# A change to a kernel

A Trainium2 kernel in raw Bass. Each change is traced through the code before it is run; then its result is given, and at the end why.

## The inputs

From the reference program:

~~~python
kernel_name = 'mk_adaln_ffn_d1_seqx_r8_a8d7c8'
~~~

The reference program's inputs, by name, type and shape:

~~~text
x: float32 [8, 128, 512]
itok_B_0_7: int32 [8]
L0_cond_W: float32 [512, 512]
L0_cond_Wr: float32 [8, 512]
L0_cond_A: float32 [8, 16, 512]
L0_cond_B: float32 [8, 512, 16]
L0_ffn_W_base: float32 [512, 512]
L0_ffn_b_base: float32 [512]
L0_ffn_W_router: float32 [8, 512]
L0_ffn_A: float32 [8, 16, 512]
L0_ffn_B: float32 [8, 512, 16]
~~~

## The kernel

This version passes the check below.

~~~python
import concourse.bass as bass
from concourse import mybir
from contextlib import ExitStack
P = 128
D = 512
KC = D // P
E = 8
R = 16
ER = E * R
NB = 8
TOKENS = NB * P
HALVES = 2
HT = TOKENS // HALVES
TILES = HT // P
SM = ER + E
CW = 2 * SM + D
M2W = SM + D
RA = M2W // 2
RB = M2W - RA
S1W = D + ER
NS = S1W // P
LANG_BIAS = 5.0
WARMUPS = 9
def adaln_ffn(nc: bass.Bass, s1_d, xt_d, m1_d, m2b_d, b2_d, bias_d, ids_d, out_d):
    f32, f32r = mybir.dt.float32, mybir.dt.float32r
    i32, u32 = mybir.dt.int32, mybir.dt.uint32
    ALU = mybir.AluOpType
    ACT = mybir.ActivationFunctionType
    with ExitStack() as ctx:
        def sb(name, shape, dt):
            return ctx.enter_context(nc.sbuf_tensor(name, shape, dt))
        def sem(name):
            return ctx.enter_context(nc.semaphore(name))
        s1 = sb("s1", [P, KC, S1W + RA], f32)
        m2b = sb("m2b", [P, KC, RB], f32)
        m1 = sb("m1", [P, KC, SM], f32)
        b2 = sb("b2", [P, D], f32)
        xt = sb("xt", [P, HALVES, KC, HT], f32)
        bias = sb("bias", [P, KC], f32)
        ids = sb("ids", [P, NB], i32)
        s1_h, s1_l = sb("s1_h", [P, KC, S1W + RA], f32r), sb("s1_l", [P, KC, S1W + RA], f32r)
        m2b_h, m2b_l = sb("m2b_h", [P, KC, RB], f32r), sb("m2b_l", [P, KC, RB], f32r)
        b2_h, b2_l = sb("b2_h", [P, D], f32r), sb("b2_l", [P, D], f32r)
        xt_h, xt_l = sb("xt_h", [P, HALVES, KC, HT], f32r), sb("xt_l", [P, HALVES, KC, HT], f32r)
        cw_h, cw_l = sb("cw_h", [P, NS, CW], f32r), sb("cw_l", [P, NS, CW], f32r)
        gt_h, gt_l = sb("gt_h", [P, 2, HALVES, HT], f32r), sb("gt_l", [P, 2, HALVES, HT], f32r)
        ident = sb("ident", [P, P], f32)
        warm = sb("warm", [P, HT], f32r)
        iota_i = sb("iota_i", [P, E], i32)
        iota = sb("iota", [P, E], f32)
        lang = sb("lang", [P, NB, E], f32)
        logit = sb("logit", [P, TILES, E], f32)
        top = sb("top", [P, TILES, E], f32)
        place = sb("place", [P, TILES, E], u32)
        diff = sb("diff", [P, TILES], f32)
        expd = sb("expd", [P, TILES], f32)
        den = sb("den", [P, TILES], f32)
        pair = sb("pair", [P, TILES, 2], f32)
        hot = sb("hot", [P, TILES, 2, E], f32)
        hotw = sb("hotw", [P, TILES, 2, E], f32)
        gate = sb("gate", [P, TILES, E], f32)
        gated = sb("gated", [P, TILES, ER], f32)
        result = sb("result", [P, KC, HALVES, HT], f32)
        ps = ctx.enter_context(nc.psum_tensor("ps", [P, 8, 512], f32))
        BANK_B = (5, 6, 7, 0, 1)
        BANK_SMALL = 2
        BANK_Z = (6, 7, 0, 1)
        BANK_T = (BANK_Z[3], BANK_SMALL)
        small = ps[:, BANK_SMALL:BANK_SMALL + TILES, :]
        in_s1 = [sem(f"in_s1_{k}") for k in range(KC)]
        in_m2b, in_m1, in_b2 = sem("in_m2b"), sem("in_m1"), sem("in_b2")
        in_bias, in_ids = sem("in_bias"), sem("in_ids")
        in_x = [sem(f"in_x_{h}") for h in range(HALVES)]
        warm_set = sem("warm_set")
        ident_set = sem("ident_set")
        iota_set = sem("iota_set")
        s1_hi, s1_lo = sem("s1_hi"), sem("s1_lo")
        m2b_hi, m2b_lo = sem("m2b_hi"), sem("m2b_lo")
        m1_hi, m1_lo = sem("m1_hi"), sem("m1_lo")
        b2_hi, b2_lo = sem("b2_hi"), sem("b2_lo")
        x_hi, x_lo = sem("x_hi"), sem("x_lo")
        a_done, b_done = sem("a_done"), sem("b_done")
        a_hi, a_lo = sem("a_hi"), sem("a_lo")
        b_hi, b_lo = sem("b_hi"), sem("b_lo")
        small1_done = sem("small1_done")
        small2_done = sem("small2_done")
        exp_in, exp_out = sem("exp_in"), sem("exp_out")
        gated_done = sem("gated_done")
        t_done = sem("t_done")
        t_hi, t_lo = sem("t_hi"), sem("t_lo")
        z_done = sem("z_done")
        z_out = sem("z_out")
        stored = sem("stored")
        dve_step = sem("dve_step")
        block = ctx.enter_context(nc.Block())
        @block.sync
        def _(sp):
            for k in range(KC):
                sp.dma_start(s1[:, k, :], s1_d[k]).then_inc(in_s1[k], 16)
            sp.dma_start(m2b[:], m2b_d).then_inc(in_m2b, 16)
            sp.dma_start(m1[:], m1_d).then_inc(in_m1, 16)
            for h in range(HALVES):
                sp.dma_start(xt[:, h], xt_d[h]).then_inc(in_x[h], 16)
                if h == 0:
                    sp.dma_start(ids[:], ids_d).then_inc(in_ids, 16)
            sp.dma_start(b2[:], b2_d).then_inc(in_b2, 16)
            sp.dma_start(bias[:], bias_d).then_inc(in_bias, 16)
            for n in range(HALVES * KC):
                h, j = n // KC, n % KC
                sp.wait_ge(z_out, n + 1)
                sp.dma_start(out_d[h, j], result[:, j, h, :]).then_inc(stored, 16)
            sp.wait_ge(stored, 16 * HALVES * KC)
        @block.gpsimd
        def _(pool):
            nc.gpsimd.memset(ident[:], 0.0).then_inc(ident_set, 1)
            nc.gpsimd.iota(iota_i[:], [[1, E]], base=0, channel_multiplier=0).then_inc(iota_set, 1)
            pool.wait_ge(ident_set, 1)
            nc.gpsimd.affine_select(out=ident[:], in_=ident[:], compare_op=ALU.not_equal, fill=1.0, base=0,
                                    pattern=[[-1, P]], channel_multiplier=1).then_inc(ident_set, 1)
        @block.scalar
        def _(act):
            def hi_x(h, k):
                if k == 0:
                    act.wait_ge(in_x[h], 16)
                nc.scalar.copy(xt_h[:, h, k, :], xt[:, h, k, :]).then_inc(x_hi, 1)
            def hi_round_b(d):
                act.wait_ge(b_done, d + 1)
                nc.scalar.copy(cw_h[:, d, SM + RA:], ps[:, BANK_B[d], 0:RB]).then_inc(b_hi, 1)
            def exponential(n):
                act.wait_ge(exp_in, n + 1)
                nc.scalar.activation(expd[:], diff[:], ACT.Exp).then_inc(exp_out, 1)
            def hi_gated(n, h, layer):
                act.wait_ge(t_done, n + 1)
                nc.scalar.copy(gt_h[:, layer, h, :], ps[:, BANK_T[layer], :]).then_inc(t_hi, 1)
            for k in range(KC):
                act.wait_ge(in_s1[k], 16)
                nc.scalar.copy(s1_h[:, k, :], s1[:, k, :]).then_inc(s1_hi, 1)
            act.wait_ge(in_m2b, 16)
            nc.scalar.copy(m2b_h[:], m2b[:]).then_inc(m2b_hi, 1)
            for d in range(NS):
                act.wait_ge(a_done, d + 1)
                nc.scalar.copy(cw_h[:, d, SM:SM + RA], ps[:, d, 0:RA]).then_inc(a_hi, 1)
            act.wait_ge(in_m1, 16)
            nc.scalar.copy(cw_h[:, 0:KC, 0:SM], m1[:]).then_inc(m1_hi, 1)
            for k in range(KC):
                hi_x(0, k)
                hi_round_b(k)
            hi_round_b(KC)
            for k in range(KC):
                hi_x(1, k)
            act.wait_ge(in_b2, 16)
            nc.scalar.copy(b2_h[:], b2[:]).then_inc(b2_hi, 1)
            n = 0
            for h in range(HALVES):
                for layer in range(2):
                    exponential(n)
                    hi_gated(n, h, layer)
                    n += 1
        @block.vector
        def _(dve):
            steps = [0]
            def then(instruction):
                steps[0] += 1
                instruction.then_inc(dve_step, 1)
                dve.wait_ge(dve_step, steps[0])
            def lo(out, whole, hi):
                return nc.vector.tensor_tensor(out, whole, hi.bitcast(f32), ALU.subtract)
            def lo_x(h, k):
                if k == 0:
                    dve.wait_ge(in_x[h], 16)
                dve.wait_ge(x_hi, KC * h + k + 1)
                lo(xt_l[:, h, k, :], xt[:, h, k, :], xt_h[:, h, k, :]).then_inc(x_lo, 1)
            def lo_round_b(d):
                dve.wait_ge(b_done, d + 1)
                dve.wait_ge(b_hi, d + 1)
                lo(cw_l[:, d, SM + RA:], ps[:, BANK_B[d], 0:RB], cw_h[:, d, SM + RA:]).then_inc(b_lo, 1)
            def gates(n, h, layer):
                c = SM * layer
                if layer == 0:
                    dve.wait_ge(small1_done, TILES * (h + 1))
                    then(nc.vector.scalar_tensor_tensor(logit[:], lang[:, TILES * h:TILES * (h + 1), :], LANG_BIAS,
                                                        small[:, :, c + ER:c + SM], ALU.mult, ALU.add))
                else:
                    dve.wait_ge(small2_done, TILES * (h + 1))
                    then(nc.vector.tensor_copy(logit[:], small[:, :, c + ER:c + SM]))
                for i in range(TILES):
                    last = nc.vector.max(top[:, i, :], logit[:, i, :])
                    if i < TILES - 1:
                        last.then_inc(dve_step, 1)
                        steps[0] += 1
                then(last)
                nc.vector.tensor_tensor(diff[:], top[:, :, 1], top[:, :, 0], ALU.subtract).then_inc(exp_in, 1)
                for i in range(TILES):
                    last = nc.vector.max_index(place[:, i, :], top[:, i, :], logit[:, i, :])
                    if i < TILES - 1:
                        last.then_inc(dve_step, 1)
                        steps[0] += 1
                then(last)
                then(nc.vector.tensor_tensor(
                    hot[:], iota[:].unsqueeze(1).unsqueeze(1).to_broadcast([P, TILES, 2, E]),
                    place[:, :, 0:2].unsqueeze(3).to_broadcast([P, TILES, 2, E]), ALU.is_equal))
                dve.wait_ge(exp_out, n + 1)
                then(nc.vector.tensor_scalar(den[:], expd[:], 0.5, 0.5, ALU.mult, ALU.add))
                then(nc.vector.reciprocal(pair[:, :, 0], den[:]))
                then(nc.vector.tensor_tensor(pair[:, :, 1], pair[:, :, 0], expd[:], ALU.mult))
                then(nc.vector.tensor_tensor(hotw[:], hot[:], pair[:].unsqueeze(3).to_broadcast([P, TILES, 2, E]),
                                             ALU.mult))
                then(nc.vector.tensor_tensor(gate[:], hotw[:, :, 0, :], hotw[:, :, 1, :], ALU.add))
                if n:
                    dve.wait_ge(t_done, n)
                nc.vector.tensor_tensor(
                    gated[:].rearrange("p t (e r) -> p t e r", e=E),
                    small[:, :, c:c + ER].rearrange("p t (e r) -> p t e r", e=E),
                    gate[:].unsqueeze(3).to_broadcast([P, TILES, E, R]), ALU.mult).then_inc(gated_done, 1)
            def lo_gated(n, h, layer):
                dve.wait_ge(t_done, n + 1)
                dve.wait_ge(t_hi, n + 1)
                lo(gt_l[:, layer, h, :], ps[:, BANK_T[layer], :], gt_h[:, layer, h, :]).then_inc(t_lo, 1)
            def finish(h, j):
                dve.wait_ge(z_done, KC * h + j + 1)
                nc.vector.scalar_tensor_tensor(result[:, j, h, :], ps[:, BANK_Z[j], :], bias[:, j:j + 1],
                                               xt[:, h, j, :], ALU.add, ALU.add).then_inc(z_out, 1)
            nc.vector.memset(warm[:].bitcast(f32), 0.0).then_inc(warm_set, 1)
            for k in range(KC):
                dve.wait_ge(in_s1[k], 16)
                dve.wait_ge(s1_hi, k + 1)
                lo(s1_l[:, k, :], s1[:, k, :], s1_h[:, k, :]).then_inc(s1_lo, 1)
            dve.wait_ge(in_m2b, 16)
            dve.wait_ge(m2b_hi, 1)
            lo(m2b_l[:], m2b[:], m2b_h[:]).then_inc(m2b_lo, 1)
            for d in range(NS):
                dve.wait_ge(a_done, d + 1)
                dve.wait_ge(a_hi, d + 1)
                lo(cw_l[:, d, SM:SM + RA], ps[:, d, 0:RA], cw_h[:, d, SM:SM + RA]).then_inc(a_lo, 1)
            dve.wait_ge(in_m1, 16)
            dve.wait_ge(m1_hi, 1)
            lo(cw_l[:, 0:KC, 0:SM], m1[:], cw_h[:, 0:KC, 0:SM]).then_inc(m1_lo, 1)
            for k in range(KC):
                lo_x(0, k)
                lo_round_b(k)
            lo_round_b(KC)
            dve.wait_ge(iota_set, 1)
            then(nc.vector.tensor_copy(iota[:], iota_i[:]))
            dve.wait_ge(in_ids, 16)
            then(nc.vector.tensor_tensor(lang[:], ids[:].unsqueeze(2).to_broadcast([P, NB, E]),
                                         iota[:].unsqueeze(1).to_broadcast([P, NB, E]), ALU.is_equal))
            for k in range(KC):
                lo_x(1, k)
            dve.wait_ge(in_b2, 16)
            dve.wait_ge(b2_hi, 1)
            lo(b2_l[:], b2[:], b2_h[:]).then_inc(b2_lo, 1)
            gates(0, 0, 0)
            lo_gated(0, 0, 0)
            gates(1, 0, 1)
            lo_gated(1, 0, 1)
            dve.wait_ge(in_bias, 16)
            finish(0, 0)
            gates(2, 1, 0)
            for j in range(1, KC):
                finish(0, j)
            lo_gated(2, 1, 0)
            gates(3, 1, 1)
            lo_gated(3, 1, 1)
            for j in range(KC):
                finish(1, j)
        @block.tensor
        def _(pe):
            def product(out, lhs, rhs, start, stop, again=False):
                nc.tensor.matmul(out, lhs[0], rhs[0], start=start, stop=False, skip_group_check=again)
                nc.tensor.matmul(out, lhs[0], rhs[1], start=False, stop=False, skip_group_check=again)
                return nc.tensor.matmul(out, lhs[1], rhs[0], start=False, stop=stop, skip_group_check=again)
            def weight(k, d):
                return [t[:, k, d * P:(d + 1) * P] for t in (s1_h, s1_l)]
            def m2a(k):
                return [t[:, k, S1W:] for t in (s1_h, s1_l)]
            def small_sums(h, i):
                for k in range(KC):
                    if h == 0 and i == 0 or h == 1 and i == 1:
                        pe.wait_ge(x_lo, KC * h + k + 1)
                    last = product(ps[:, BANK_SMALL + i, 0:2 * SM],
                                   [t[:, h, k, i * P:(i + 1) * P] for t in (xt_h, xt_l)],
                                   [t[:, k, 0:2 * SM] for t in (cw_h, cw_l)], k == 0, k == KC - 1)
                last.then_inc(small1_done, 1)
            def z_part(h, j):
                for k in range(KC):
                    product(ps[:, BANK_Z[j], :],
                            [t[:, k, 2 * SM + j * P:2 * SM + (j + 1) * P] for t in (cw_h, cw_l)],
                            [t[:, h, k, :] for t in (xt_h, xt_l)], k == 0, False)
            def z_lora1(h, j):
                product(ps[:, BANK_Z[j], :],
                        [t[:, KC, 2 * SM + j * P:2 * SM + (j + 1) * P] for t in (cw_h, cw_l)],
                        [t[:, 0, h, :] for t in (gt_h, gt_l)], False, False)
            def z_lora2(h, j):
                product(ps[:, BANK_Z[j], :], [t[:, j * P:(j + 1) * P] for t in (b2_h, b2_l)],
                        [t[:, 1, h, :] for t in (gt_h, gt_l)], False, True).then_inc(z_done, 1)
            def transposes(n, layer):
                pe.wait_ge(gated_done, n + 1)
                for i in range(TILES):
                    last = nc.tensor.transpose(ps[:, BANK_T[layer], i * P:(i + 1) * P], gated[:, i, :], ident[:])
                last.then_inc(t_done, 1)
            def small_lora(n, h):
                pe.wait_ge(t_lo, n + 1)
                for i in range(TILES):
                    product(ps[:, BANK_SMALL + i, SM:2 * SM], [t[:, 0, h, i * P:(i + 1) * P] for t in (gt_h, gt_l)],
                            [t[:, KC, SM:2 * SM] for t in (cw_h, cw_l)], False, True, again=True).then_inc(small2_done, 1)
            pe.wait_ge(warm_set, 1)
            for _ in range(WARMUPS):
                nc.tensor.matmul(ps[:, BANK_B[2], :], warm[:, 0:P], warm[:], start=True, stop=True)
            for k in range(KC):
                pe.wait_ge(s1_hi, k + 1)
                if k < KC - 1:
                    for d in range(NS):
                        nc.tensor.matmul(ps[:, d, 0:RA], weight(k, d)[0], m2a(k)[0], start=k == 0, stop=False)
                    pe.wait_ge(s1_lo, k + 1)
                    for d in range(NS):
                        nc.tensor.matmul(ps[:, d, 0:RA], weight(k, d)[0], m2a(k)[1], start=False, stop=False)
                        nc.tensor.matmul(ps[:, d, 0:RA], weight(k, d)[1], m2a(k)[0], start=False, stop=False)
                else:
                    pe.wait_ge(s1_lo, k + 1)
                    for d in range(NS):
                        product(ps[:, d, 0:RA], weight(k, d), m2a(k), False, True).then_inc(a_done, 1)
            pe.wait_ge(m2b_lo, 1)
            for d in range(NS):
                if BANK_B[d] < NS:
                    pe.wait_ge(a_lo, BANK_B[d] + 1)
                for k in range(KC):
                    last = product(ps[:, BANK_B[d], 0:RB], weight(k, d), [t[:, k, :] for t in (m2b_h, m2b_l)],
                                   k == 0, k == KC - 1)
                last.then_inc(b_done, 1)
            pe.wait_ge(a_lo, NS)
            pe.wait_ge(m1_lo, 1)
            for i in range(TILES):
                if i == TILES - 1:
                    pe.wait_ge(b_lo, 1)
                small_sums(0, i)
            for h in range(HALVES):
                n = 2 * h
                if h == 0:
                    pe.wait_ge(b_lo, NS)
                for j in (0, 1):
                    if h == 1:
                        pe.wait_ge(z_out, j + 1)
                    z_part(h, j)
                if h == 0:
                    pe.wait_ge(ident_set, 2)
                else:
                    pe.wait_ge(z_out, KC)
                transposes(n, 0)
                z_part(h, 2)
                small_lora(n, h)
                z_part(h, 3)
                z_lora1(h, 0)
                z_lora1(h, 1)
                transposes(n + 1, 1)
                z_lora1(h, 2)
                z_lora1(h, 3)
                if h == 0:
                    for i in (1, 2, 3):
                        small_sums(1, i)
                    pe.wait_ge(t_lo, 2)
                    small_sums(1, 0)
                    pe.wait_ge(b2_lo, 1)
                pe.wait_ge(t_lo, n + 2)
                for j in range(KC):
                    z_lora2(h, j)
def kernel(x, itok_B_0_7, L0_cond_W, L0_cond_Wr, L0_cond_A, L0_cond_B, L0_ffn_W_base, L0_ffn_b_base, L0_ffn_W_router,
           L0_ffn_A, L0_ffn_B):
    import numpy as np
    import concourse.bacc as bacc
    from concourse.bass_utils import run_bass_kernel_spmd
    def chunks(a):
        return a.reshape(KC, P, a.shape[1]).transpose(1, 0, 2)
    f = np.asarray
    x, w1, w2 = f(x), f(L0_cond_W), f(L0_ffn_W_base)
    b1t = f(L0_cond_B).transpose(1, 0, 2).reshape(D, ER)
    a1t = f(L0_cond_A).reshape(ER, D).T
    a2t = f(L0_ffn_A).reshape(ER, D).T
    m2t = np.concatenate([a2t, f(L0_ffn_W_router).T, w2.T], axis=1)
    arrays = {
        "s1": np.concatenate([w1, b1t, m2t[:, :RA]], axis=1).reshape(KC, P, S1W + RA),
        "xt": x.reshape(HALVES, HT, KC, P).transpose(0, 3, 2, 1),
        "m1": chunks(np.concatenate([a1t, f(L0_cond_Wr).T], axis=1)),
        "m2b": chunks(m2t[:, RA:]),
        "b2": f(L0_ffn_B).transpose(0, 2, 1).reshape(ER, D),
        "bias": f(L0_ffn_b_base).reshape(KC, P).T,
        "ids": np.broadcast_to(f(itok_B_0_7), (P, NB)),
    }
    arrays = {f"in_{n}": np.ascontiguousarray(a) for n, a in arrays.items()}
    nc = bacc.Bacc("TRN2", target_bir_lowering=False, num_devices=1)
    args = [nc.dram_tensor(n, a.shape, mybir.dt.from_np(a.dtype), kind="ExternalInput").ap()
            for n, a in arrays.items()]
    out = nc.dram_tensor("out", (HALVES, KC, P, HT), mybir.dt.float32, kind="ExternalOutput").ap()
    adaln_ffn(nc, *args, out)
    r = run_bass_kernel_spmd(nc, [arrays], core_ids=[0])
    return f(r.results[0]["out"]).transpose(0, 3, 1, 2).reshape(NB, P, D)
~~~

## The check

Each version is built for the chip and then run in the instruction-level simulator with its race detector on. The run must end, and the outputs must be finite and agree with the reference within bounds. A version can fail by a data race, a semaphore race, a deadlock, NaN or inf, wrong values, a read of memory that it has not written, or a refusal by the build. The simulator fills memory that was never written with NaN and refuses most reads of bytes that still belong to an earlier tile.

## Change 1, to the kernel above

~~~diff
--- before.py
+++ after.py
@@ -19,8 +19,13 @@
 RB = M2W - RA
 S1W = D + ER
 NS = S1W // P
+S1_PIECES = [[(0, RA + 2 * P), (RA + 2 * P, RA + S1W)]] + [[(0, RA + S1W)]] * (KC - 1)
+S1_READY = [sum(len(p) for p in S1_PIECES[:k + 1]) for k in range(KC)]
+Q = HT // 2
+Z_PIECES = [(h, j, 0, HT) for h in range(HALVES) for j in range(KC)]
+Z_PIECES[-1:] = [(HALVES - 1, KC - 1, 0, Q), (HALVES - 1, KC - 1, Q, HT)]
 LANG_BIAS = 5.0
-WARMUPS = 9
+WARMUPS = 13
 def adaln_ffn(nc: bass.Bass, s1_d, xt_d, m1_d, m2b_d, b2_d, bias_d, ids_d, out_d):
     f32, f32r = mybir.dt.float32, mybir.dt.float32r
     i32, u32 = mybir.dt.int32, mybir.dt.uint32
@@ -45,7 +50,7 @@
         cw_h, cw_l = sb("cw_h", [P, NS, CW], f32r), sb("cw_l", [P, NS, CW], f32r)
         gt_h, gt_l = sb("gt_h", [P, 2, HALVES, HT], f32r), sb("gt_l", [P, 2, HALVES, HT], f32r)
         ident = sb("ident", [P, P], f32)
-        warm = sb("warm", [P, HT], f32r)
+        warm = sb("warm", [P, 2], f32r)
         iota_i = sb("iota_i", [P, E], i32)
         iota = sb("iota", [P, E], f32)
         lang = sb("lang", [P, NB, E], f32)
@@ -67,7 +72,7 @@
         BANK_Z = (6, 7, 0, 1)
         BANK_T = (BANK_Z[3], BANK_SMALL)
         small = ps[:, BANK_SMALL:BANK_SMALL + TILES, :]
-        in_s1 = [sem(f"in_s1_{k}") for k in range(KC)]
+        in_s1 = [[sem(f"in_s1_{k}_{i}") for i in range(len(S1_PIECES[k]))] for k in range(KC)]
         in_m2b, in_m1, in_b2 = sem("in_m2b"), sem("in_m1"), sem("in_b2")
         in_bias, in_ids = sem("in_bias"), sem("in_ids")
         in_x = [sem(f"in_x_{h}") for h in range(HALVES)]
@@ -96,7 +101,8 @@
         @block.sync
         def _(sp):
             for k in range(KC):
-                sp.dma_start(s1[:, k, :], s1_d[k]).then_inc(in_s1[k], 16)
+                for i, (a, b) in enumerate(S1_PIECES[k]):
+                    sp.dma_start(s1[:, k, a:b], s1_d[k, :, a:b]).then_inc(in_s1[k][i], 16)
             sp.dma_start(m2b[:], m2b_d).then_inc(in_m2b, 16)
             sp.dma_start(m1[:], m1_d).then_inc(in_m1, 16)
             for h in range(HALVES):
@@ -105,11 +111,10 @@
                     sp.dma_start(ids[:], ids_d).then_inc(in_ids, 16)
             sp.dma_start(b2[:], b2_d).then_inc(in_b2, 16)
             sp.dma_start(bias[:], bias_d).then_inc(in_bias, 16)
-            for n in range(HALVES * KC):
-                h, j = n // KC, n % KC
+            for n, (h, j, a, b) in enumerate(Z_PIECES):
                 sp.wait_ge(z_out, n + 1)
-                sp.dma_start(out_d[h, j], result[:, j, h, :]).then_inc(stored, 16)
-            sp.wait_ge(stored, 16 * HALVES * KC)
+                sp.dma_start(out_d[h, j, :, a:b], result[:, j, h, a:b]).then_inc(stored, 16)
+            sp.wait_ge(stored, 16 * len(Z_PIECES))
         @block.gpsimd
         def _(pool):
             nc.gpsimd.memset(ident[:], 0.0).then_inc(ident_set, 1)
@@ -131,10 +136,12 @@
                 nc.scalar.activation(expd[:], diff[:], ACT.Exp).then_inc(exp_out, 1)
             def hi_gated(n, h, layer):
                 act.wait_ge(t_done, n + 1)
-                nc.scalar.copy(gt_h[:, layer, h, :], ps[:, BANK_T[layer], :]).then_inc(t_hi, 1)
-            for k in range(KC):
-                act.wait_ge(in_s1[k], 16)
-                nc.scalar.copy(s1_h[:, k, :], s1[:, k, :]).then_inc(s1_hi, 1)
+                for q in range(0, HT, Q):
+                    nc.scalar.copy(gt_h[:, layer, h, q:q + Q], ps[:, BANK_T[layer], q:q + Q]).then_inc(t_hi, 1)
+            for k in range(KC):
+                for i, (a, b) in enumerate(S1_PIECES[k]):
+                    act.wait_ge(in_s1[k][i], 16)
+                    nc.scalar.copy(s1_h[:, k, a:b], s1[:, k, a:b]).then_inc(s1_hi, 1)
             act.wait_ge(in_m2b, 16)
             nc.scalar.copy(m2b_h[:], m2b[:]).then_inc(m2b_hi, 1)
             for d in range(NS):
@@ -214,17 +221,21 @@
                     gate[:].unsqueeze(3).to_broadcast([P, TILES, E, R]), ALU.mult).then_inc(gated_done, 1)
             def lo_gated(n, h, layer):
                 dve.wait_ge(t_done, n + 1)
-                dve.wait_ge(t_hi, n + 1)
-                lo(gt_l[:, layer, h, :], ps[:, BANK_T[layer], :], gt_h[:, layer, h, :]).then_inc(t_lo, 1)
-            def finish(h, j):
-                dve.wait_ge(z_done, KC * h + j + 1)
-                nc.vector.scalar_tensor_tensor(result[:, j, h, :], ps[:, BANK_Z[j], :], bias[:, j:j + 1],
-                                               xt[:, h, j, :], ALU.add, ALU.add).then_inc(z_out, 1)
+                for i, q in enumerate(range(0, HT, Q)):
+                    dve.wait_ge(t_hi, 2 * n + i + 1)
+                    lo(gt_l[:, layer, h, q:q + Q], ps[:, BANK_T[layer], q:q + Q],
+                       gt_h[:, layer, h, q:q + Q]).then_inc(t_lo, 1)
+            def finish(n):
+                h, j, a, b = Z_PIECES[n]
+                dve.wait_ge(z_done, n + 1)
+                nc.vector.scalar_tensor_tensor(result[:, j, h, a:b], ps[:, BANK_Z[j], a:b], bias[:, j:j + 1],
+                                               xt[:, h, j, a:b], ALU.add, ALU.add).then_inc(z_out, 1)
             nc.vector.memset(warm[:].bitcast(f32), 0.0).then_inc(warm_set, 1)
             for k in range(KC):
-                dve.wait_ge(in_s1[k], 16)
-                dve.wait_ge(s1_hi, k + 1)
-                lo(s1_l[:, k, :], s1[:, k, :], s1_h[:, k, :]).then_inc(s1_lo, 1)
+                for i, (a, b) in enumerate(S1_PIECES[k]):
+                    dve.wait_ge(in_s1[k][i], 16)
+                    dve.wait_ge(s1_hi, S1_READY[k] - len(S1_PIECES[k]) + i + 1)
+                    lo(s1_l[:, k, a:b], s1[:, k, a:b], s1_h[:, k, a:b]).then_inc(s1_lo, 1)
             dve.wait_ge(in_m2b, 16)
             dve.wait_ge(m2b_hi, 1)
             lo(m2b_l[:], m2b[:], m2b_h[:]).then_inc(m2b_lo, 1)
@@ -254,15 +265,16 @@
             gates(1, 0, 1)
             lo_gated(1, 0, 1)
             dve.wait_ge(in_bias, 16)
-            finish(0, 0)
+            finish(0)
+            finish(1)
             gates(2, 1, 0)
-            for j in range(1, KC):
-                finish(0, j)
+            for j in range(2, KC):
+                finish(j)
             lo_gated(2, 1, 0)
             gates(3, 1, 1)
             lo_gated(3, 1, 1)
-            for j in range(KC):
-                finish(1, j)
+            for n in range(KC, len(Z_PIECES)):
+                finish(n)
         @block.tensor
         def _(pe):
             def product(out, lhs, rhs, start, stop, again=False):
@@ -270,9 +282,9 @@
                 nc.tensor.matmul(out, lhs[0], rhs[1], start=False, stop=False, skip_group_check=again)
                 return nc.tensor.matmul(out, lhs[1], rhs[0], start=False, stop=stop, skip_group_check=again)
             def weight(k, d):
-                return [t[:, k, d * P:(d + 1) * P] for t in (s1_h, s1_l)]
+                return [t[:, k, RA + d * P:RA + (d + 1) * P] for t in (s1_h, s1_l)]
             def m2a(k):
-                return [t[:, k, S1W:] for t in (s1_h, s1_l)]
+                return [t[:, k, 0:RA] for t in (s1_h, s1_l)]
             def small_sums(h, i):
                 for k in range(KC):
                     if h == 0 and i == 0 or h == 1 and i == 1:
@@ -290,35 +302,42 @@
                 product(ps[:, BANK_Z[j], :],
                         [t[:, KC, 2 * SM + j * P:2 * SM + (j + 1) * P] for t in (cw_h, cw_l)],
                         [t[:, 0, h, :] for t in (gt_h, gt_l)], False, False)
-            def z_lora2(h, j):
-                product(ps[:, BANK_Z[j], :], [t[:, j * P:(j + 1) * P] for t in (b2_h, b2_l)],
-                        [t[:, 1, h, :] for t in (gt_h, gt_l)], False, True).then_inc(z_done, 1)
+            def z_lora2(h):
+                for hh, j, a, b in Z_PIECES:
+                    if hh == h:
+                        product(ps[:, BANK_Z[j], a:b], [t[:, j * P:(j + 1) * P] for t in (b2_h, b2_l)],
+                                [t[:, 1, h, a:b] for t in (gt_h, gt_l)], False, True).then_inc(z_done, 1)
             def transposes(n, layer):
                 pe.wait_ge(gated_done, n + 1)
                 for i in range(TILES):
                     last = nc.tensor.transpose(ps[:, BANK_T[layer], i * P:(i + 1) * P], gated[:, i, :], ident[:])
                 last.then_inc(t_done, 1)
             def small_lora(n, h):
-                pe.wait_ge(t_lo, n + 1)
+                pe.wait_ge(t_lo, 2 * n + 2)
                 for i in range(TILES):
                     product(ps[:, BANK_SMALL + i, SM:2 * SM], [t[:, 0, h, i * P:(i + 1) * P] for t in (gt_h, gt_l)],
                             [t[:, KC, SM:2 * SM] for t in (cw_h, cw_l)], False, True, again=True).then_inc(small2_done, 1)
             pe.wait_ge(warm_set, 1)
             for _ in range(WARMUPS):
-                nc.tensor.matmul(ps[:, BANK_B[2], :], warm[:, 0:P], warm[:], start=True, stop=True)
-            for k in range(KC):
-                pe.wait_ge(s1_hi, k + 1)
-                if k < KC - 1:
-                    for d in range(NS):
-                        nc.tensor.matmul(ps[:, d, 0:RA], weight(k, d)[0], m2a(k)[0], start=k == 0, stop=False)
-                    pe.wait_ge(s1_lo, k + 1)
-                    for d in range(NS):
-                        nc.tensor.matmul(ps[:, d, 0:RA], weight(k, d)[0], m2a(k)[1], start=False, stop=False)
-                        nc.tensor.matmul(ps[:, d, 0:RA], weight(k, d)[1], m2a(k)[0], start=False, stop=False)
-                else:
-                    pe.wait_ge(s1_lo, k + 1)
-                    for d in range(NS):
-                        product(ps[:, d, 0:RA], weight(k, d), m2a(k), False, True).then_inc(a_done, 1)
+                nc.tensor.matmul(ps[:, BANK_B[2], :], warm[:, 0:1].to_broadcast([P, P]), warm[:, 0:1].to_broadcast([P, 512]),
+                                 start=True, stop=True)
+            for k in range(KC - 1):
+                for d in range(NS):
+                    if k == 0 and RA + d * P >= S1_PIECES[0][0][1]:
+                        pe.wait_ge(s1_hi, 2)
+                    else:
+                        pe.wait_ge(s1_hi, S1_READY[k] - (k == 0))
+                    nc.tensor.matmul(ps[:, d, 0:RA], weight(k, d)[0], m2a(k)[0], start=k == 0, stop=False)
+                for d in range(NS):
+                    if k == 0 and RA + d * P < S1_PIECES[0][0][1]:
+                        pe.wait_ge(s1_lo, 1)
+                    else:
+                        pe.wait_ge(s1_lo, S1_READY[k])
+                    nc.tensor.matmul(ps[:, d, 0:RA], weight(k, d)[0], m2a(k)[1], start=False, stop=False)
+                    nc.tensor.matmul(ps[:, d, 0:RA], weight(k, d)[1], m2a(k)[0], start=False, stop=False)
+            pe.wait_ge(s1_lo, S1_READY[KC - 1])
+            for d in range(NS):
+                product(ps[:, d, 0:RA], weight(KC - 1, d), m2a(KC - 1), False, True).then_inc(a_done, 1)
             pe.wait_ge(m2b_lo, 1)
             for d in range(NS):
                 if BANK_B[d] < NS:
@@ -350,19 +369,18 @@
                 small_lora(n, h)
                 z_part(h, 3)
                 z_lora1(h, 0)
+                transposes(n + 1, 1)
                 z_lora1(h, 1)
-                transposes(n + 1, 1)
                 z_lora1(h, 2)
                 z_lora1(h, 3)
                 if h == 0:
                     for i in (1, 2, 3):
                         small_sums(1, i)
-                    pe.wait_ge(t_lo, 2)
+                    pe.wait_ge(t_lo, 4)
                     small_sums(1, 0)
                     pe.wait_ge(b2_lo, 1)
-                pe.wait_ge(t_lo, n + 2)
-                for j in range(KC):
-                    z_lora2(h, j)
+                pe.wait_ge(t_lo, 2 * n + 4)
+                z_lora2(h)
 def kernel(x, itok_B_0_7, L0_cond_W, L0_cond_Wr, L0_cond_A, L0_cond_B, L0_ffn_W_base, L0_ffn_b_base, L0_ffn_W_router,
            L0_ffn_A, L0_ffn_B):
     import numpy as np
@@ -377,7 +395,7 @@
     a2t = f(L0_ffn_A).reshape(ER, D).T
     m2t = np.concatenate([a2t, f(L0_ffn_W_router).T, w2.T], axis=1)
     arrays = {
-        "s1": np.concatenate([w1, b1t, m2t[:, :RA]], axis=1).reshape(KC, P, S1W + RA),
+        "s1": np.concatenate([m2t[:, :RA], w1, b1t], axis=1).reshape(KC, P, S1W + RA),
         "xt": x.reshape(HALVES, HT, KC, P).transpose(0, 3, 2, 1),
         "m1": chunks(np.concatenate([a1t, f(L0_cond_Wr).T], axis=1)),
         "m2b": chunks(m2t[:, RA:]),
~~~

### Trace

1. Hunks in order.
- Constants: `S1_PIECES`, `S1_READY`, `Q`, `Z_PIECES` are added, `WARMUPS` goes 9 to 13.
- `warm` shrinks to [P, 2]; `in_s1` becomes a list of lists.
- The sync engine loads s1 in pieces and stores output by `Z_PIECES`.
- ScalarE: `hi_gated` makes two copies, and the s1 rounding goes by piece.
- VectorE: `lo_gated` works in two halves, `finish(n)` goes by piece, s1 lows go by piece, and `finish(1)` moves before `gates(2, 1, 0)`.
- TensorE: `weight`/`m2a` offsets, `z_lora2` by piece, new `t_lo` counts, broadcast warmups, a rewritten first phase, and `transposes(n + 1, 1)` before `z_lora1(h, 1)`.
- Host: the s1 column order.

2. Constants. RA = RB = 324, S1W = 640, row 964. `S1_PIECES[0]` = (0, 580), (580, 964); the others are (0, 964). `S1_READY` = [2, 3, 4, 5]. Q = 256. `Z_PIECES` has 7 full entries, then (1, 3, 0, 256) and (1, 3, 256, 512), 9 in all.

3. Does the layout match? The host puts m2t[:, :324] at 0..323, w1 at 324..835, b1t at 836..963. `m2a` reads 0:RA. `weight(k, 0)` reads 324:452 and `weight(k, 4)` reads 836:964. These are the same matrices as before, and both sides agree.

4. s1 semaphores. Each piece has its own DMA semaphore reaching 16, so no two DMAs share one. ScalarE raises `s1_hi` to 1, 2 (k=0), then 3, 4, 5. VectorE waits `S1_READY[k] - len + i + 1`: k=0 gives 1, 2; k=1 gives 3; k=3 gives 5. TensorE at k=0: d=0,1 have starts 324, 452, below 580, so they wait 1, and `weight(0, 1)` ends exactly at 580; d=2 starts at 580 and waits `s1_hi` 2. The lows wait 1 for d=0,1 and 2 from d=2. k=1 waits 3 and 3, k=2 waits 4, and the last product waits `s1_lo` 5, where each low was made after its high. Every read is covered.

5. Warmups. `warm` has two elements, both written by the memset before `warm_set`. The operands are `warm[:, 0:1].to_broadcast(...)`, step 0 in the free dimension, [P, 128] and [P, 512]. The output is 512 fp32, one bank (7). Its next use is B with d=2, start=True at k=0. Partition dim 0 keeps its own step. The Trainium skill does not say that a zero step is illegal for a matmul operand, so a small doubt remains about the builder.

6. `t_hi`/`t_lo` counts. n-th call raises both by 2. VectorE waits 2n+1, 2n+2. `small_lora` waits 2n+2: 2 and 6. `pe.wait_ge(t_lo, 4)` covers n=1, and `2 * n + 4` gives 4 and 8. The full count reaches 8. TensorE therefore overwrites BANK_T only after both halves have been read by both engines.

7. What happens inside one `hi_gated`/`lo_gated` pair? ScalarE reads `ps[:, BANK_T[layer], 0:256]`, increments `t_hi`, and goes straight on to read columns 256:512 with no wait. VectorE, released at `t_hi` 2n+1, reads columns 0:256 of the same bank. For n=0 that is bank 1 and all four quadrants, read by two engines at once. Formerly `dve.wait_ge(t_hi, n + 1)` followed the only ScalarE read. The skill's PSUM page says different engines on one bank and quadrant collide even with disjoint columns, and names ScalarE read against VectorE read as raising the error. Nothing in the new code orders VectorE's first half against ScalarE's second. This is a bank conflict on all four calls.

8. The output split. `z_lora2(1)` on bank 1: first piece writes 0:256 and raises `z_done` to 8; the next three matmuls write 256:512 of the same bank at once. `finish(7)` waits `z_done` 8 and reads `ps[:, 1, 0:256]`. Does anything hold it until the second piece is finished? Only `finish(8)` waits for 9. If VectorE has got through `finish(4..6)` by then, its read overlaps TensorE's write; otherwise it comes later, as each finish is a 512-column op. The order is undefined in either case: a write against a read in one bank, bytes disjoint.

9. Accumulation group in bank 1. `z_part` starts it over 512 columns; piece one ends with stop=True on 0:256, and piece two continues with start=False on 256:512. The bits are set per column, and stop has no hardware effect, so values add correctly. A group check kept by bank could object to piece two; the printed lines do not settle it.

10. Deadlock by the moved finish. `finish(1)` needs `z_done` 2. The h=0 `z_lora2` needs `t_lo` 4 (after `lo_gated(1, 0, 1)`), `b2_lo`, and small sums whose `x_lo` was given earlier. None needs `gates(2)`. h=1 waits `z_out` 1, 2, both given. `gates(2)` then needs `small1_done` 8, already issued by TensorE, and yields `gated_done` 3; `finish(2)`, `finish(3)` give `z_out` 4 before `transposes(2, 0)`. No cycle.

11. Moved transposes. `transposes(n + 1, 1)` writes bank 2 after `gated_done` n+2, when VectorE has read `small`. `z_lora1(h, 1)` writes bank 7 only and needs gt layer 0, covered by `small_lora`. `small_sums(1, 1..3)` follow that same gated wait. Order is kept.

12. Stores. Entry n waits `z_out` n+1, and VectorE issues finishes 0..8 in `Z_PIECES` order. The last wait is 144 = 16·9. Slices of `out_d[h, j, :, a:b]` match `result[:, j, h, a:b]`. The store path closes.

13. Weighing. Counts, layout and progress hold. What stands out is bank sharing: ScalarE and VectorE both reading BANK_T after the first half copy, met first, then TensorE against VectorE in bank 1 at the end. All bytes are disjoint or read-only, so a detector that compares bytes alone would let it pass; one that keeps the bank rule would report it. The forecast is a PSUM bank conflict, with a pass as the main alternative and a refusal over the broadcast or group check a minor one.

Verdict before the run: it fails with a data race (chance of passing: 42 in 100).

### Result

The version failed with a data race.

~~~text
PsumBankConflict: PSUM bank conflict (core 0): DVE READ(ps) and the earlier Activation READ(ps) both use PSUM bank 1, partitions 0-31, and nothing orders them: the earlier instruction is Activation instruction #29 and engine DVE is only synchronized with Activation instructions through #28.
Prior Instruction I-143 : ACT TensorCopy out=[dt.float32r@gt_h_set+256:[[2048, 128], [1, 256]]] in=[dt.float32@ps_set+768:[[4096, 128], [1, 256]]]  update:S[t_hi]++1
Current Instruction I-270 : DVE TensorTensor wait:S[t_hi]>=1 out=[dt.float32r@gt_l_set:[[2048, 128], [1, 256]]] in=[dt.float32@ps_set+512:[[4096, 128], [1, 256]], dt.float32@gt_h_set:[[2048, 128], [1, 256]]] op=AluOpType.subtract  update:S[t_lo]++1
~~~

## Trying a fix

Step 7 found this: in bank 1, VectorE's I-270, released by `t_hi` 1, reads columns 0:256 while nothing orders ScalarE's I-143, #29, on 256:512; VectorE is synchronized only through #28. Step 8's `z_done` 8 has the same slip, so both readers must wait for the whole bank.

~~~diff
--- before.py
+++ after.py
@@ -222,11 +222,11 @@
             def lo_gated(n, h, layer):
                 dve.wait_ge(t_done, n + 1)
-                for i, q in enumerate(range(0, HT, Q)):
-                    dve.wait_ge(t_hi, 2 * n + i + 1)
+                dve.wait_ge(t_hi, 2 * n + 2)
+                for q in range(0, HT, Q):
                     lo(gt_l[:, layer, h, q:q + Q], ps[:, BANK_T[layer], q:q + Q],
                        gt_h[:, layer, h, q:q + Q]).then_inc(t_lo, 1)
             def finish(n):
                 h, j, a, b = Z_PIECES[n]
-                dve.wait_ge(z_done, n + 1)
+                dve.wait_ge(z_done, KC * h + j + 1)
                 nc.vector.scalar_tensor_tensor(result[:, j, h, a:b], ps[:, BANK_Z[j], a:b], bias[:, j:j + 1],
                                                xt[:, h, j, a:b], ALU.add, ALU.add).then_inc(z_out, 1)
@@ -304,8 +304,7 @@
                         [t[:, 0, h, :] for t in (gt_h, gt_l)], False, False)
             def z_lora2(h):
-                for hh, j, a, b in Z_PIECES:
-                    if hh == h:
-                        product(ps[:, BANK_Z[j], a:b], [t[:, j * P:(j + 1) * P] for t in (b2_h, b2_l)],
-                                [t[:, 1, h, a:b] for t in (gt_h, gt_l)], False, True).then_inc(z_done, 1)
+                for j in range(KC):
+                    product(ps[:, BANK_Z[j], :], [t[:, j * P:(j + 1) * P] for t in (b2_h, b2_l)],
+                            [t[:, 1, h, :] for t in (gt_h, gt_l)], False, True).then_inc(z_done, 1)
             def transposes(n, layer):
                 pe.wait_ge(gated_done, n + 1)
~~~

`t_hi` 2n + 2 puts both ScalarE reads before either VectorE read. `z_done` now counts eight whole-bank products; entries 7 and 8 both wait for 8, after the last write to bank 1, and the half stores stay. This also removes the split group's `stop` doubt. `z_out` still reaches 9 and `t_lo` 8, so no wait starves. The remaining risk is a hidden conflict in lines the run had not reached. Chance of passing: 91 in 100.

The patched version passed the check.

The pass confirms that `t_hi` 2n + 2 closes the reported conflict, and no further one showed; the patched version was not run on a chip. It cures both faults, giving up the read overlap and the split of the last product. The hunks for step 8 were not tested alone. In "both readers must wait for the whole bank", the must is too strong for `finish(7)`: a TensorE wait for `z_out` 8 before the second piece would also order the two.

## Why change 1 failed

The deciding rule, stated by the message and by the Trainium skill's PSUM page, is that two engines may not use one bank and quadrant unordered, even for two reads of disjoint columns. Before the change, one full-width copy and the wait after it kept the engines apart.

The same rule covers a TensorE write beside a VectorE read; there, one full-width `z_lora2` product came before each `z_done`.

A chip would be harmed when the reads overlap, which the code invites. The page measured ScalarE-read with VectorE-read raising the collision error, with mostly wrong data. This kernel was not run on a chip.

The trace in hindsight. Step 7 decided the case, and it holds.

Step 8's second fault was not reached by the failing run. The patched version does not have it, since `z_lora2` writes each bank whole before it raises `z_done`. Step 8's remark on how far VectorE has got is a guess on timing.

The builder doubt in step 5 is settled for the check: the failing version was built and ran to the conflict, and the patched version keeps the broadcast warmups and passed. The doubt in step 9 is settled only for the build, which accepted the split group. Its sums in a split bank 1 were never run to the end, because the patched version no longer splits that product.

To carry over. When a PSUM read or write is split into column pieces so that a second engine can start after the first piece, check whether the first engine's next piece lies in the same bank and quadrant. Disjoint columns do not help, and neither does both sides only reading.
